# A change to a kernel

A Trainium2 kernel in raw Bass. Each change is traced through the code before it is run; then its result is given, and at the end why.

## The inputs

From the reference program:

~~~python
kernel_name = 'mk_lm_tower_d1_tok_ids512_r4_99c064'
~~~

The reference program's inputs, by name, type and shape:

~~~text
x: int32 [4, 512]
L0_tok_W: float32 [128, 50257]
L0_attn_A: float32 [128, 128]
L0_attn_B: float32 [128, 128]
L0_attn_C: float32 [128, 128]
L0_attn_Wg: float32 [128, 128]
L0_attn_bg: float32 [128]
L0_attn_Wo: float32 [128, 128]
L0_attn_bo: float32 [128]
L0_ffn_gate_w: float32 [8, 128]
L0_ffn_w1: float32 [8, 512, 128]
L0_ffn_w2: float32 [8, 128, 512]
L0_ffn_w3: float32 [8, 512, 128]
L0_ffn_sw1: float32 [512, 128]
L0_ffn_sw2: float32 [128, 512]
~~~

## The kernel

This version passes the check below. Parts that the changes do not touch are left out, as marked.

~~~python
from contextlib import ExitStack
import numpy as np
import concourse.bass as bass
from concourse import mybir
P = 128
BATCH, SEQ = 4, 512
EXPERTS, INNER = 8, 512
CHUNK = 16
CHUNKS = SEQ // CHUNK
WARM = 40
MEET = 5
COLS = CHUNKS * BATCH
PADK = -(-WARM // CHUNK)
XB = PADK + CHUNKS
XW = BATCH * XB
STEPS = WARM + CHUNK
MAIN = (1 + WARM) * COLS
ROWS = BATCH * SEQ
TILES = ROWS // P
GROUPS = TILES // 4
GC = 4 * P
PPP = 2
PAIRS = TILES // 2
PC = 2 * P
MAX_STEP = 32
HIGH_STEP = MAX_STEP + 6
FIRST_TILE = -WARM % CHUNK
IC = INNER // P
PARTS = 8
UPS = 4
WEIGHTS = 6
BLOCKS = TILES + EXPERTS - 1
RING = 4
SLOTS = 20
BESIDE = 4
INVERT_AT = 0
FEW = BLOCKS // RING * RING
X_SCALE = 2.0 ** 8
EPS = 1e-5
TOL = 2.0 ** -18
F32 = mybir.dt.float32
I32 = mybir.dt.int32
F16 = mybir.dt.float16
ALU = mybir.AluOpType
ACT = mybir.ActivationFunctionType
AX = mybir.AxisListType
C_IDENT, C_RANK, C_ONES, C_REV, C_CARRY, C_BLOCK, C_POW = 0, 128, 256, 384, 512, 640, 824
C_END = 840
C_LANE, C_NTH, C_ROW, C_SPARE, C_LATE = 0, 128, 151, 167, 190
def shape_constants():
    c = np.zeros((P, C_END), np.float32)
    j = np.arange(P)
    c[:, C_IDENT:C_IDENT + P] = np.eye(P)
    c[:, C_RANK:C_RANK + P] = -(j[:, None] >= j[None, :]).astype(np.float32)
    c[:, C_ONES:C_ONES + P] = 1.0
    c[:, C_REV:C_REV + P] = np.tile(EXPERTS - np.arange(EXPERTS), TILES)
    c[:, C_CARRY:C_CARRY + P] = np.tile(np.arange(TILES) > 0, EXPERTS)
    c[:, C_BLOCK:C_BLOCK + BLOCKS * EXPERTS] = np.repeat(np.arange(BLOCKS), EXPERTS)
    c[:, C_POW:C_POW + TILES] = -0.5
    return c
def index_constants():
    c = np.zeros((P, C_LATE), np.float32)
    q, t, k = np.arange(P)[:, None], np.arange(TILES)[None, :], np.arange(BLOCKS)[None, :]
    c[:, C_LANE:C_LANE + P] = np.arange(P)
    c[:, C_NTH:C_NTH + BLOCKS] = k
    c[:, C_ROW:C_ROW + TILES] = q * TILES + t + 1
    c[:, C_SPARE:C_SPARE + BLOCKS] = ROWS + k * P + q + 1
    return c
def build(nc, tok, consts, places, emb, sq, bg, bo, gate, w1, w3, w2, sw1, sw2, out, x_rows):
    with ExitStack() as ctx:
        def sb(name, shape, dt=F32):
            return ctx.enter_context(nc.sbuf_tensor(name, shape, dt))
        def sem(name):
            return ctx.enter_context(nc.semaphore(name))
        bank = [ctx.enter_context(nc.psum_tensor(f"bank{i}", [P, 512], F32)) for i in range(8)]
        turned = (bank[4], bank[7])
        tok_sb = sb("tok_sb", [P, TILES], I32)
        cst = sb("cst", [P, C_END])
        late = sb("late", [P, C_LATE])
        sq_sb = sb("sq_sb", [P, 6, P])
        bg_sb = sb("bg_sb", [P, 1])
        half_bg = sb("half_bg", [P, 1])
# ... lines 83 to 94 left out
        scale_i, unscale_i = (sb(n, [P, WEIGHTS], I32) for n in ("scale_i", "unscale_i"))
        factor = sb("factor", [P, 6])
        inv_w1w3, inv_w1w3w2, inv_sw = (sb(n, [P, 1]) for n in ("inv_w1w3", "inv_w1w3w2", "inv_sw"))
        ident16 = sb("ident16", [P, P], F16)
        w1_sb = sb("w1_sb", [P, EXPERTS * INNER])
        w3_sb = sb("w3_sb", [P, EXPERTS * INNER])
        w2_sb = sb("w2_sb", [P, EXPERTS * INNER])
        sw1_sb = sb("sw1_sb", [P, INNER])
        sw2_sb = sb("sw2_sb", [P, INNER])
        ident = cst[:, C_IDENT:C_IDENT + P]
# ... lines 105 to 121 left out
        wgc = sb("wgc", [P, P])
        gate_t = sb("gate_t", [P, 2, PC])
        gated = sb("gated", [P, 2, PC])
        attn_out = sb("attn_out", [P, TILES, P])
        stats2 = sb("stats2", [P, TILES, 6])
        meanvar2 = sb("meanvar2", [P, TILES, 2])
        vareps2 = sb("vareps2", [P, TILES])
        rstd2 = sb("rstd2", [P, TILES])
        norm2 = sb("norm2", [P, 4, P])
        rows = sb("rows", [P, TILES, 2 * P], F16)
        x_ffn = sb("x_ffn", [P, 2, TILES * P], F16)
        ET = EXPERTS * TILES
        logits = sb("logits", [P, ET])
# ... lines 135 to 159 left out
        lane_hot = w1_sb[:, 2 * INNER:2 * INNER + TILES * P // 2].bitcast(F16).rearrange("q (t p) -> q t p", p=P)
        act_hi, act_lo = (w[:, 0:TILES * P * IC // 2].bitcast(F16).rearrange("i (g n j) -> i g n j", g=GROUPS, n=IC)
                          for w in (states, w3_sb))
        xblk_beside = sb("xblk", [P, BESIDE, 2 * P], F16)
        xblk_under = w1_sb[:, 4 * INNER:].bitcast(F16).rearrange("q (k d) -> q k d", d=2 * P)
        def xblk(k):
            v = k % SLOTS
            return xblk_beside[:, v, :] if v < BESIDE else xblk_under[:, v - BESIDE, :]
        xblk_t = sb("xblk_t", [P, 2, 2 * P], F16)
        silu, prod = (w3_sb[:, i * 2 * INNER:(i + 1) * 2 * INNER].rearrange("i (u j) -> i u j", u=2) for i in range(2))
        out_part = sb("out_part", [P, 2, P])
        prod_hi, prod_lo = (w1_sb[:, i * INNER:(i + 1) * INNER].bitcast(F16).rearrange("i (u j) -> i u j", u=2)
                            for i in range(2))
        out_blk = [sb(f"out_blk{i}", [P, P]) for i in range(RING)]
        tok_in, small_in = sem("tok_in"), sem("small_in")
        w_in = [sem(f"w_in{j}") for j in range(3 * PARTS)]
        max_ready, max_turned, diag_ready, max_spread, scales_ready, ident16_ready = (
            sem(n) for n in ("max_ready", "max_turned", "diag_ready", "max_spread", "scales_ready", "ident16_ready"))
        w_high, sh_split, w_split = sem("w_high"), sem("sh_split"), sem("w_split")
        sh_weights_in = sem("sh_weights_in")
        late_in = sem("late_in")
# ... lines 181 to 188 left out
        wgc_done, wgc_ready, c_done, wg_done, tanh_ready, gated_ready, wo_done, attn_ready = (
            sem(n) for n in ("wgc_done", "wgc_ready", "c_done", "wg_done", "tanh_ready", "gated_ready", "wo_done",
                             "attn_ready"))
        var2_ready, rstd2_ready, rows_ready, rows_turned, xffn_ready, logits_done = (
            sem(n) for n in ("var2_ready", "rstd2_ready", "rows_ready", "rows_turned", "xffn_ready", "logits_done"))
        norm2_ready, rows_high = sem("norm2_ready"), sem("rows_high")
        onehot_ready, counts_done, hots_ready, inverse_done, index_ready, experts_ready = (
            sem(n) for n in ("onehot_ready", "counts_done", "hots_ready", "inverse_done", "index_ready",
                             "experts_ready"))
        x_stored = sem("x_stored")
        up_done, gelu_done, act_high, down_done, base_ready, base_stored = (
            sem(n) for n in ("up_done", "gelu_done", "act_high", "down_done", "base_ready", "base_stored"))
        act_low = sem("act_low")
        xblk_in = [sem(f"xblk_in{k}") for k in range(BLOCKS)]
        out_stored = [sem(f"out_stored{i}") for i in range(RING)]
        blk_turned, xt_ready, h_done, silu_ready, prod_ready = (
            sem(n) for n in ("blk_turned", "xt_ready", "h_done", "silu_ready", "prod_ready"))
        prod_turned, prod_high, prod_low, y_done, part_ready, outb_ready = (
            sem(n) for n in ("prod_turned", "prod_high", "prod_low", "y_done", "part_ready", "outb_ready"))
        block = ctx.enter_context(nc.Block())
        def pipelined(eng, body, lag):
            eng.wait_ge(experts_ready, 1)
            few = eng.value_load(few_blocks[0:1, 0:1], min_val=0, max_val=1)
            for k in range(FEW - 1):
                body(k, k % RING, k, BLOCKS)
            for is_few, end in ((0, BLOCKS), (1, FEW)):
                with eng.If(few == is_few):
                    for k in range(FEW - 1, end + lag):
                        body(k, k % RING, k, end)
        def pair_tiles(n):
            t = (FIRST_TILE + 2 * n) % TILES
            return (t, t + 1)
        def part(j):
            width = EXPERTS * INNER // PARTS
            return slice(j % PARTS * width, (j % PARTS + 1) * width)
        def ts4(n):
            return slice(n % 2 * 2, n % 2 * 2 + 2)
        def ring_count(k, v):
            return (k - v) * (16 // RING) + 16
        x_at = x_in[:].rearrange("h (p b k) -> h p b k", p=CHUNK, b=BATCH)
        by_batch = lambda ap: ap.rearrange("h (b c) -> h b c", b=BATCH)
        scale, unscale = scale_i[:].bitcast(F32), unscale_i[:].bitcast(F32)
        silu_in, prod_scale, y_unscale, gelu_in, act_scale, base_unscale = (factor[:, i:i + 1] for i in range(6))
        @block.sync
        def _(sp):
            def per_tile(rows_of, g):
                return rows_of.rearrange("(q t) d -> q t d", t=TILES)[:, 4 * g:4 * g + 4, :]
            sp.dma_start(tok_sb[:], tok).then_inc(tok_in, 16)
            sp.dma_start(cst[:], consts).then_inc(small_in, 16)
            sp.dma_start(sq_sb[:], sq).then_inc(small_in, 16)
            sp.dma_start(bg_sb[:], bg).then_inc(small_in, 16)
            sp.dma_start(bo_sb[:], bo.to_broadcast([P, P])).then_inc(small_in, 16)
            sp.dma_start(gate_sb[:], gate).then_inc(small_in, 16)
            sp.wait_ge(gathered[0], 32)
            sp.dma_start(sw1_sb[:], sw1).then_inc(sh_weights_in, 16)
            sp.dma_start(sw2_sb[:], sw2).then_inc(sh_weights_in, 16)
            for j in range(3 * PARTS):
                if 1 + j < PAIRS:
                    sp.wait_ge(gathered[1 + j], 32)
                w_sb, w = ((w1_sb, w1), (w3_sb, w3), (w2_sb, w2))[j // PARTS]
                sp.dma_start(w_sb[:, part(j)], w[:, part(j)]).then_inc(w_in[j], 16)
            sp.dma_start(late[:], places).then_inc(late_in, 16)
            for g in range(GROUPS):
                sp.wait_ge(rows_ready, 2 * g + 2)
                sp.dma_start(per_tile(x_rows, g), rows[:, 4 * g:4 * g + 4, :]).then_inc(x_stored, 16)
            for g in range(GROUPS):
                sp.wait_ge(base_ready, g + 1)
                sp.dma_start(per_tile(out[0:ROWS, :], g), attn_out[:, 4 * g:4 * g + 4, :]).then_inc(base_stored, 16)
            sp.wait_ge(base_stored, 16 * GROUPS)
        @block.gpsimd
        def _(pool):
            pool.wait_ge(tok_in, 16)
            for n in range(PAIRS + 2):
                if n < PAIRS:
# ... lines 263 to 266 left out
                if n >= 2:
                    t0 = pair_tiles(n - 2)[0]
                    if n == 2:
                        pool.wait_ge(small_in, 80)
                    pool.wait_ge(var_ready, n - 1)
                    pool.tensor_tensor(rstd[:, t0:t0 + 2], vareps[:, t0:t0 + 2], cst[:, C_POW:C_POW + 2], ALU.pow
                                       ).then_inc(rstd_ready, 1)
            pool.wait_ge(norm_ready, TILES)
            for g in range(GROUPS):
                ts = slice(4 * g, 4 * g + 4)
                pool.tensor_tensor(emb_rows[:, ts, :], emb_rows[:, ts, :],
                                   bo_sb[:].unsqueeze(1).to_broadcast([P, 4, P]), ALU.add).then_inc(resid_ready, 1)
            for s in range(PAIRS + 1):
                if s < PAIRS:
                    ts = slice(2 * s, 2 * s + 2)
                    pool.wait_ge(var2_ready, s + 1)
                    pool.tensor_tensor(rstd2[:, ts], vareps2[:, ts], cst[:, C_POW:C_POW + 2], ALU.pow
                                       ).then_inc(rstd2_ready, 1)
                if s >= 1:
                    n = s - 1
                    ts = slice(2 * n, 2 * n + 2)
                    pool.wait_ge(rows_high, n + 1)
                    pool.tensor_tensor(rows[:, ts, P:2 * P], norm2[:, ts4(n), :], rows[:, ts, 0:P], ALU.subtract
                                       ).then_inc(rows_ready, 1)
            pool.wait_ge(x_stored, 16 * GROUPS)
            pool.wait_ge(w_split, 1)
            pool.wait_ge(inverse_done, 1)
            pool.wait_ge(index_ready, 1)
            def take_block(k):
                if k >= SLOTS:
                    pool.wait_ge(blk_turned, k - SLOTS + 1)
                pool.indirect_dma_start(out=xblk(k), out_offset=None, in_=x_rows,
                                        in_offset=bass.IndirectOffsetOnAxis(ap=row_in[:, k:k + 1], axis=0),
                                        ).then_inc(xblk_in[k], 16)
            def add_block(k):
                pool.wait_ge(outb_ready, k + 1)
                pool.indirect_dma_start(out=out, out_offset=bass.IndirectOffsetOnAxis(ap=row_of[:, k:k + 1], axis=0),
                                        in_=out_blk[k % RING][:], in_offset=None, compute_op=ALU.add
                                        ).then_inc(out_stored[k % RING], 16)
# ... lines 306 to 323 left out
        def _(pe):
            pe.wait_ge(small_in, 80)
            pe.matmul(bank[4][:, 0:P], c_nat, wgt, start=True, stop=True).then_inc(wgc_done, 1)
            def turn_pair(n):
                if n >= 2:
                    pe.wait_ge(x_ready, n - 1)
                for i in range(2):
                    pe.wait_ge(norm_ready, 2 * n + i + 1)
                    mm = pe.transpose(bank[2 + n % 2][:, i * P:(i + 1) * P], norm_rows[:, n % 2 * 2 + i, :], ident)
                mm.then_inc(norm_turned, 1)
# ... lines 334 to 359 left out
            with pe.If(ok == 0):
                pe.wait_ge(state_ready, 1 + STEPS)
                with pe.Fori(0, CHUNKS) as c:
                    for p in range(CHUNK):
                        pre = bank[p % 2][:, 0:BATCH]
                        pe.matmul(pre.unsqueeze(2), bt, x_at[:, p, :, bass.ds(c + PADK, 1)], start=True, stop=False)
                        pe.wait_ge(seq_state, c * CHUNK + (p + 1))
                        pe.matmul(pre, at, piece[:, (p - 1) % CHUNK, :], start=False, stop=True).then_inc(seq_pre, 1)
                pe.wait_ge(seq_kept, CHUNKS)
            pe.wait_ge(wgc_ready, 1)
            pe.wait_ge(ident16_ready, 1)
            pe.wait_ge(sh_split, 3)
            pe.wait_ge(state_ready, 1 + STEPS)
            def kept(n):
                return states[:, MAIN + n * PC:MAIN + (n + 1) * PC]
            def gate(n):
                if n >= 2:
                    pe.wait_ge(tanh_ready, n - 1)
                pe.matmul(bank[2 + n % 2][:, 0:PC], wgc[:], kept(n), start=True, stop=True).then_inc(wg_done, 1)
            halves = ((0, 0), (0, 1), (1, 0))
            def up(n):
                g, i = divmod(n, IC)
                if n >= UPS:
                    pe.wait_ge(act_low, n - UPS + 1)
                for j, (a, b) in enumerate(halves):
                    mm = pe.matmul(ups[n % UPS][:], sw1_hl[:, a, i * P:(i + 1) * P], x_ffn[:, b, g * GC:(g + 1) * GC],
                                   start=(j == 0), stop=(j == 2))
                mm.then_inc(up_done, 1)
            gate(0)
            for s in range(PAIRS + 5):
# ... lines 390 to 396 left out
                if 0 <= s - 1 < PAIRS:
# ... lines 398 to 401 left out
                    for i in range(2):
                        mm = pe.matmul(bank[4 + n % 2][:, i * P:(i + 1) * P], gated[:, n % 2, i * P:(i + 1) * P], wot,
                                       start=True, stop=True)
                    mm.then_inc(wo_done, 1)
                if 0 <= s - 4 < PAIRS:
                    n = s - 4
                    if n >= 1:
                        pe.wait_ge(xffn_ready, n)
                    pe.wait_ge(rows_ready, n + 1)
                    for h in range(2):
                        for i in range(2):
                            mm = pe.transpose(bank[6][:].bitcast(F16)[:, (2 * h + i) * P:(2 * h + i + 1) * P],
                                              rows[:, 2 * n + i, h * P:(h + 1) * P], ident16[:])
                    mm.then_inc(rows_turned, 1)
                if 0 <= s - 5 < PAIRS:
                    n = s - 5
                    pe.wait_ge(xffn_ready, n + 1)
                    for t in range(2 * n, 2 * n + 2):
                        for h in range(2):
# ... lines 421 to 451 left out
            for m in range(TILES):
# ... lines 453 to 455 left out
                if m == INVERT_AT:
                    pe.wait_ge(hots_ready, 1)
                    for t in range(TILES):
                        mm = pe.matmul(bank[4][:, 0:BLOCKS], lane_hot[:, t, :], nth_row[:, t, :],
                                       start=(t == 0), stop=(t == TILES - 1))
                    mm.then_inc(inverse_done, 1)
            pe.wait_ge(w_split, 3)
            pe.wait_ge(experts_ready, 1)
            pe.wait_ge(base_ready, GROUPS - 1)
            def turn_block(k, v, static):
                pe.wait_ge(xblk_in[k], 16)
                if static is None or static >= 1:
                    pe.wait_ge(xt_ready, k)
                for h in range(2):
                    mm = pe.transpose(bank[5][:].bitcast(F16)[:, h * P:(h + 1) * P], xblk(k)[:, h * P:(h + 1) * P],
                                      ident16[:])
                mm.then_inc(blk_turned, 1)
            expert_of = [pe.alloc_register(f"expert_of{v}") for v in range(RING)]
            def load_expert(k, v):
                pe.reg_load(expert_of[v], block_expert[0:1, bass.ds(k, 1)])
            def step(k, v, static, end):
                live = lambda d: static is None or 0 <= static - d < end
                u = v % 2
                if live(0):
                    e = pe.snap(expert_of[v], min_val=0, max_val=EXPERTS - 1)
                    pe.wait_ge(xt_ready, k + 1)
                    if static == 1:
                        pe.wait_ge(base_ready, GROUPS)
                    if static is None or static >= 2:
                        pe.wait_ge(prod_ready, k - 1)
                    for w_hl, hb in ((w1_hl, bank[u]), (w3_hl, bank[2 + u])):
                        w = w_hl[:].rearrange("d h c -> d (h c)")
                        for j, (a, b) in enumerate(halves):
                            mm = pe.matmul(hb[:], xblk_t[:, u, b * P:(b + 1) * P],
                                           w[:, bass.ds(e * INNER + a * EXPERTS * INNER, INNER)],
                                           start=(j == 0), stop=(j == 2))
                        mm.then_inc(h_done, 1)
                if live(-1):
                    load_expert(k + 1, (v + 1) % RING)
                    turn_block(k + 1, (v + 1) % RING, None if static is None else static + 1)
                if live(1):
                    pe.wait_ge(prod_ready, k)
                    if static is None or static >= 3:
                        pe.wait_ge(prod_low, k - 2)
                    for i in range(IC):
                        mm = pe.transpose(turned[1 - u][:, i * P:(i + 1) * P], prod[:, 1 - u, i * P:(i + 1) * P], ident)
                    mm.then_inc(prod_turned, 1)
                if live(2):
                    e2 = pe.snap(expert_of[(v - 2) % RING], min_val=0, max_val=EXPERTS - 1)
                    pe.wait_ge(prod_low, k - 1)
                    if static is None or static >= 3:
                        pe.wait_ge(outb_ready, k - 2)
                    w = w2_hl[:].rearrange("i c h d -> i (c h d)")
                    for i in range(IC):
                        at_i = e2 * (2 * INNER) + 2 * i * P
                        for a, width in ((0, 2 * P), (1, P)) if i == 0 else ((1, P), (0, 2 * P)):
                            mm = pe.matmul(bank[6][:, 0:width], (prod_hi, prod_lo)[a][:, u, i * P:(i + 1) * P],
                                           w[:, bass.ds(at_i, width)],
                                           start=(i == 0 and a == 0), stop=(i == IC - 1 and a == 0))
                    mm.then_inc(y_done, 1)
            load_expert(0, 0)
            turn_block(0, 0, 0)
            pipelined(pe, step, 2)
        @block.scalar
        def _(act):
# ... lines 521 to 538 left out
            with act.If(ok == 0):
                with act.Fori(0, CHUNKS) as c:
                    for p in range(CHUNK):
                        act.wait_ge(seq_pre, c * CHUNK + (p + 1))
                        act.activation(piece[:, p, :], bank[p % 2][:, 0:BATCH], ACT.Tanh).then_inc(seq_state, 1)
                    act.wait_ge(seq_state, c * CHUNK + (CHUNK + 1))
                    act.activation(states[:, MAIN:].rearrange("h (p b c) -> h p b c", p=CHUNK, b=BATCH)[:, :, :, bass.ds(c, 1)],
                                   piece[:].unsqueeze(3), ACT.Copy).then_inc(seq_kept, 1)
                    act.wait_ge(seq_kept, c + 1)
            act.wait_ge(bg_ready, 1)
            def gate(n):
                act.wait_ge(wg_done, n + 1)
                if n >= 2:
                    act.wait_ge(gated_ready, n - 1)
                act.activation(gate_t[:, n % 2, :], bank[2 + n % 2][:, 0:PC], ACT.Tanh, bias=half_bg[:, 0:1], scale=0.5
                               ).then_inc(tanh_ready, 1)
            def shared(n):
                if n < GROUPS * IC:
                    act.wait_ge(up_done, n + 1)
                    act.activation(ups[n % UPS][:], ups[n % UPS][:], ACT.Gelu, scale=gelu_in).then_inc(gelu_done, 1)
                if n >= 1:
                    m = n - 1
                    g, i = divmod(m, IC)
                    act.wait_ge(gelu_done, m + 1)
                    act.activation(act_hi[:, g, i, :], ups[m % UPS][:], ACT.Copy, scale=act_scale
                                   ).then_inc(act_high, 1)
            gate(0)
            for s in range(PAIRS + 4):
                if s + 1 < PAIRS:
                    gate(s + 1)
                if 0 <= s - 2 < PAIRS:
                    n = s - 2
                    act.wait_ge(norm2_ready, 2 * n + 2)
                    act.activation(rows[:, 2 * n:2 * n + 2, 0:P], norm2[:, ts4(n), :], ACT.Copy).then_inc(rows_high, 1)
                if s >= 4:
                    n = s - 4
                    act.wait_ge(rows_turned, n + 1)
                    act.activation(x_ffn[:, :, n * PC:(n + 1) * PC],
                                   bank[6][:].bitcast(F16)[:, 0:2 * PC].rearrange("d (h c) -> d h c", h=2), ACT.Copy
                                   ).then_inc(xffn_ready, 1)
                if s == PAIRS:
                    act.wait_ge(w_split, 1)
                    shared(0)
            for n in range(1, GROUPS * IC + 1):
                shared(n)
            def take_turned(k, u):
                act.wait_ge(blk_turned, k + 1)
                act.activation(xblk_t[:, u, :], bank[5][:].bitcast(F16)[:, 0:2 * P], ACT.Copy).then_inc(xt_ready, 1)
            def step(k, v, static, end):
                live = lambda d: static is None or 0 <= static - d < end
                u = v % 2
                if live(0):
                    act.wait_ge(h_done, k * 2 + 1)
                    if static is None or static >= 2:
                        act.wait_ge(prod_ready, k - 1)
                    act.activation(silu[:, u, :], bank[u][:], ACT.Silu, scale=silu_in).then_inc(silu_ready, 1)
                if live(-1):
                    take_turned(k + 1, 1 - u)
                if live(1):
                    act.wait_ge(prod_turned, k)
                    if static is None or static >= 3:
                        act.wait_ge(y_done, k - 2)
                    act.activation(prod_hi[:, 1 - u, :], turned[1 - u][:], ACT.Copy).then_inc(prod_high, 1)
            take_turned(0, 0)
            pipelined(act, step, 1)
        @block.vector
        def _(dve):
            n_step = [0]
            def then_wait(ins):
                n_step[0] += 1
                ins.then_inc(dve_step, 1)
                dve.wait_ge(dve_step, n_step[0])
            dve.memset(states[:, 0:COLS], 0.0).then_inc(state_ready, 1)
            dve.memset(piece[:, CHUNK - 1, :], 0.0).then_inc(seq_state, 1)
            dve.memset(x_at[:, :, :, 0:PADK], 0.0).then_inc(pads_zero, 1)
            dve.wait_ge(small_in, 80)
            dve.tensor_scalar(half_bg[:], bg_sb[:], 0.5, None, ALU.mult).then_inc(bg_ready, 1)
            dve.tensor_copy(ident16[:], ident).then_inc(ident16_ready, 1)
            def statistics(src, st, mv, ve, tiles, ready, unit=1.0):
                for t in tiles:
                    ins = dve.bn_stats(st[:, t, :], src[:, t, :])
                then_wait(ins)
                for t in tiles:
                    ins = dve.bn_aggr(mv[:, t, :], st[:, t, :])
                then_wait(ins)
                ts = slice(tiles[0], tiles[-1] + 1)
                dve.tensor_scalar(ve[:, ts], mv[:, ts, 1], EPS, unit, ALU.add, ALU.mult).then_inc(ready, 1)
            def normalise(dst, src, mv, rs, tiles, n, ready):
                for i, t in enumerate(tiles):
                    dve.tensor_scalar(dst[:, n % 2 * 2 + i, :], src[:, t, :], mv[:, t, 0:1], rs[:, t:t + 1],
                                      ALU.subtract, ALU.mult).then_inc(ready, 1)
            def greatest(out_col, src):
                return dve.tensor_reduce(out_col, src, AX.X, ALU.max, apply_absolute_value=True)
            def greatest_part(j):
                dve.wait_ge(w_in[j], 16)
                return greatest(part_max[:, j // PARTS, j % PARTS:j % PARTS + 1],
                                (w1_sb, w3_sb, w2_sb)[j // PARTS][:, part(j)])
# ... lines 636 to 683 left out
            def low_part(lo, hi, w, c, j):
                dve.wait_ge(w_high, (c - 1) * EXPERTS + j + 1)
                ins = dve.scalar_tensor_tensor(out=lo, in0=w, scalar=scale[:, c:c + 1], in1=hi,
                                               op0=ALU.mult, op1=ALU.subtract)
                if j == EXPERTS - 1:
                    ins.then_inc(w_split, 1)
            def w3_low(j):
                cols = slice(j * INNER, (j + 1) * INNER)
                low_part(w3_hl[:, 1, cols], w3_hl[:, 0, cols], w3_sb[:, cols], 1, j)
            def w2_low(j):
                chunks = slice(j * IC, (j + 1) * IC)
                low_part(w2_hl[:, chunks, 1, :], w2_hl[:, chunks, 0, :],
                         w2_sb[:, j * INNER:(j + 1) * INNER].rearrange("i (c d) -> i c d", d=P), 2, j)
# ... lines 697 to 699 left out
            dve.wait_ge(state_ready, 1 + STEPS - MEET)
            then_wait(dve.tensor_tensor(diff[:], met[:, :, 1:CHUNKS], last[:, :, 0:CHUNKS - 1], ALU.subtract))
            then_wait(dve.tensor_tensor(diff2[:], diff[:], diff[:], ALU.mult))
            then_wait(dve.tensor_scalar(close[:], diff2[:], TOL * TOL, None, ALU.is_le))
# ... lines 704 to 706 left out
            dve.tensor_copy(agree_i[:], agree[:]).then_inc(agree_ready, 1)
            for j in range(EXPERTS - 4, EXPERTS):
                w3_low(j)
            for s in range(PAIRS + 2):
                if s < PAIRS:
                    n = s
                    dve.wait_ge(tanh_ready, n + 1)
                    dve.wait_ge(c_done, n + 1)
                    if n >= 2:
                        dve.wait_ge(wo_done, n - 1)
                    dve.scalar_tensor_tensor(out=gated[:, n % 2, :], in0=gate_t[:, n % 2, :], scalar=1.0,
                                             in1=bank[n % 2][:, 0:PC], op0=ALU.add, op1=ALU.mult).then_inc(gated_ready, 1)
                if 0 <= s - 1 < PAIRS:
                    n = s - 1
# ... lines 721 to 726 left out
                                             ).then_inc(attn_ready, 1)
                if 0 <= s - 2 < PAIRS:
                    n = s - 2
                    dve.wait_ge(rstd2_ready, n + 1)
                    if n >= 2:
                        dve.wait_ge(rows_ready, n - 1)
                    normalise(norm2, attn_out, meanvar2, rstd2, (2 * n, 2 * n + 1), n, norm2_ready)
                if 0 <= s - 1 < PAIRS:
                    n = s - 1
                    dve.wait_ge(attn_ready, n + 1)
                    statistics(attn_out, stats2, meanvar2, vareps2, (2 * n, 2 * n + 1), var2_ready, X_SCALE ** -2)
            def act_low_half(n):
                g, i = divmod(n, IC)
                dve.wait_ge(act_high, n + 1)
                dve.scalar_tensor_tensor(out=act_lo[:, g, i, :], in0=ups[n % UPS][:], scalar=act_scale,
                                         in1=act_hi[:, g, i, :], op0=ALU.mult, op1=ALU.subtract
                                         ).then_inc(act_low, 1)
# ... lines 744 to 802 left out
            def take_down(g):
                ts = slice(4 * g, 4 * g + 4)
                dve.wait_ge(down_done, g + 1)
                dve.scalar_tensor_tensor(out=attn_out[:, ts, :],
                                         in0=bank[2 + g % 2][:].rearrange("q (t d) -> q t d", t=4),
                                         scalar=base_unscale, in1=attn_out[:, ts, :], op0=ALU.mult, op1=ALU.add
                                         ).then_inc(base_ready, 1)
# ... lines 810 to 812 left out
                    w2_low(n - 5)
                if n == 3 * IC - 1:
                    take_down(0)
            for g in range(1, GROUPS):
                take_down(g)
            def step(k, v, static, end):
                live = lambda d: static is None or 0 <= static - d < end
                u, w = v % 2, (v - 2) % RING
                if live(0):
                    dve.wait_ge(silu_ready, k + 1)
                    dve.wait_ge(h_done, k * 2 + 2)
                    if static is None or static >= 2:
                        dve.wait_ge(prod_turned, k - 1)
                    dve.scalar_tensor_tensor(out=prod[:, u, :], in0=bank[2 + u][:], scalar=prod_scale, in1=silu[:, u, :],
                                             op0=ALU.mult, op1=ALU.mult).then_inc(prod_ready, 1)
                def out_first():
                    dve.wait_ge(y_done, k - 1)
                    dve.tensor_scalar(out_part[:, u, :], bank[6][:, P:2 * P], y_unscale, None, ALU.mult
                                      ).then_inc(part_ready, 1)
                def low_half():
                    dve.wait_ge(prod_high, k)
                    dve.tensor_tensor(prod_lo[:, 1 - u, :], turned[1 - u][:], prod_hi[:, 1 - u, :], ALU.subtract
                                      ).then_inc(prod_low, 1)
                if live(2) and live(0):
                    out_first()
                if live(1):
                    low_half()
                if live(2):
                    if not live(0):
                        out_first()
                    dve.wait_ge(part_ready, k - 1)
                    if static is None or static - 2 >= RING:
                        dve.wait_ge(out_stored[w], ring_count(k - 2 - RING, w))
                    dve.scalar_tensor_tensor(out=out_blk[w][:], in0=bank[6][:, 0:P], scalar=y_unscale,
                                             in1=out_part[:, u, :], op0=ALU.mult, op1=ALU.add).then_inc(outb_ready, 1)
            pipelined(dve, step, 2)
_ARGS = ("tok", "consts", "places", "emb", "sq", "bg", "bo", "gate", "w1", "w3", "w2", "sw1", "sw2")
def kernel(x, L0_tok_W, L0_attn_A, L0_attn_B, L0_attn_C, L0_attn_Wg, L0_attn_bg, L0_attn_Wo, L0_attn_bo,
# ... lines 851 to 871 left out
    aps = [nc.dram_tensor(n, arrays[n].shape, mybir.dt.from_np(arrays[n].dtype), kind="ExternalInput").ap()
           for n in _ARGS]
    out = nc.dram_tensor("out", (ROWS + BLOCKS * P, P), F32, kind="ExternalOutput").ap()
    x_rows = nc.dram_tensor("x_rows", (ROWS, 2 * P), F16).ap()
    build(nc, *aps, out, x_rows)
    got = run_bass_kernel_spmd(nc, [arrays], core_ids=[0])
    return got.results[0]["out"][0:ROWS].reshape(BATCH, SEQ, P)
~~~

## The check

Each version is built for the chip and then run in the instruction-level simulator with its race detector on. The run must end, and the outputs must be finite and agree with the reference within bounds. A version can fail by a data race, a semaphore race, a deadlock, NaN or inf, wrong values, a read of memory that it has not written, or a refusal by the build. The simulator fills memory that was never written with NaN and refuses most reads of bytes that still belong to an earlier tile. The race detector takes semaphore waits and drains, with what follows from them, as order. Queue order serves between TensorE's matmuls and transposes, except in the row-tile case below; on another engine it does not order a compute instruction's write after an earlier compute instruction's read, whatever the distance. It also counts as data races, when nothing orders them, two engines on one PSUM bank and 32-partition quadrant, reads included; two matmuls from different row tiles of one tiling mode into one bank and quadrant; and two Pool instructions in which different Q7 cores both read or both write the same 16 partitions, the cores being counted from each operand's start partition. A wait on an engine's compute instruction covers its earlier compute instructions. Most reads of SBUF or PSUM bytes last written under another tensor's name are refused, padding included.

## Change 1, to the kernel above

~~~diff
--- before.py
+++ after.py
@@ -95,7 +95,6 @@
         scale_i, unscale_i = (sb(n, [P, WEIGHTS], I32) for n in ("scale_i", "unscale_i"))
         factor = sb("factor", [P, 6])
         inv_w1w3, inv_w1w3w2, inv_sw = (sb(n, [P, 1]) for n in ("inv_w1w3", "inv_w1w3w2", "inv_sw"))
-        ident16 = sb("ident16", [P, P], F16)
         w1_sb = sb("w1_sb", [P, EXPERTS * INNER])
         w3_sb = sb("w3_sb", [P, EXPERTS * INNER])
         w2_sb = sb("w2_sb", [P, EXPERTS * INNER])
@@ -127,8 +126,8 @@
         meanvar2 = sb("meanvar2", [P, TILES, 2])
         vareps2 = sb("vareps2", [P, TILES])
         rstd2 = sb("rstd2", [P, TILES])
-        norm2 = sb("norm2", [P, 4, P])
-        rows = sb("rows", [P, TILES, 2 * P], F16)
+        shift2 = sb("shift2", [P, TILES])
+        norm2 = sb("norm2", [P, TILES, P])
         x_ffn = sb("x_ffn", [P, 2, TILES * P], F16)
         ET = EXPERTS * TILES
         logits = sb("logits", [P, ET])
@@ -160,12 +159,12 @@
         lane_hot = w1_sb[:, 2 * INNER:2 * INNER + TILES * P // 2].bitcast(F16).rearrange("q (t p) -> q t p", p=P)
         act_hi, act_lo = (w[:, 0:TILES * P * IC // 2].bitcast(F16).rearrange("i (g n j) -> i g n j", g=GROUPS, n=IC)
                           for w in (states, w3_sb))
-        xblk_beside = sb("xblk", [P, BESIDE, 2 * P], F16)
-        xblk_under = w1_sb[:, 4 * INNER:].bitcast(F16).rearrange("q (k d) -> q k d", d=2 * P)
+        xblk_beside = sb("xblk", [P, BESIDE, P])
+        xblk_under = w1_sb[:, 4 * INNER:].rearrange("q (k d) -> q k d", d=P)
         def xblk(k):
             v = k % SLOTS
             return xblk_beside[:, v, :] if v < BESIDE else xblk_under[:, v - BESIDE, :]
-        xblk_t = sb("xblk_t", [P, 2, 2 * P], F16)
+        xblk_t = sb("xblk_t", [P, 3, 2 * P], F16)
         silu, prod = (w3_sb[:, i * 2 * INNER:(i + 1) * 2 * INNER].rearrange("i (u j) -> i u j", u=2) for i in range(2))
         out_part = sb("out_part", [P, 2, P])
         prod_hi, prod_lo = (w1_sb[:, i * INNER:(i + 1) * INNER].bitcast(F16).rearrange("i (u j) -> i u j", u=2)
@@ -173,8 +172,8 @@
         out_blk = [sb(f"out_blk{i}", [P, P]) for i in range(RING)]
         tok_in, small_in = sem("tok_in"), sem("small_in")
         w_in = [sem(f"w_in{j}") for j in range(3 * PARTS)]
-        max_ready, max_turned, diag_ready, max_spread, scales_ready, ident16_ready = (
-            sem(n) for n in ("max_ready", "max_turned", "diag_ready", "max_spread", "scales_ready", "ident16_ready"))
+        max_ready, max_turned, diag_ready, max_spread, scales_ready = (
+            sem(n) for n in ("max_ready", "max_turned", "diag_ready", "max_spread", "scales_ready"))
         w_high, sh_split, w_split = sem("w_high"), sem("sh_split"), sem("w_split")
         sh_weights_in = sem("sh_weights_in")
         late_in = sem("late_in")
@@ -189,9 +188,9 @@
         wgc_done, wgc_ready, c_done, wg_done, tanh_ready, gated_ready, wo_done, attn_ready = (
             sem(n) for n in ("wgc_done", "wgc_ready", "c_done", "wg_done", "tanh_ready", "gated_ready", "wo_done",
                              "attn_ready"))
-        var2_ready, rstd2_ready, rows_ready, rows_turned, xffn_ready, logits_done = (
-            sem(n) for n in ("var2_ready", "rstd2_ready", "rows_ready", "rows_turned", "xffn_ready", "logits_done"))
-        norm2_ready, rows_high = sem("norm2_ready"), sem("rows_high")
+        var2_ready, rstd2_ready, shift2_ready, norm2_ready, rows_turned, xffn_high, xffn_ready, logits_done = (
+            sem(n) for n in ("var2_ready", "rstd2_ready", "shift2_ready", "norm2_ready", "rows_turned", "xffn_high",
+                             "xffn_ready", "logits_done"))
         onehot_ready, counts_done, hots_ready, inverse_done, index_ready, experts_ready = (
             sem(n) for n in ("onehot_ready", "counts_done", "hots_ready", "inverse_done", "index_ready",
                              "experts_ready"))
@@ -201,19 +200,19 @@
         act_low = sem("act_low")
         xblk_in = [sem(f"xblk_in{k}") for k in range(BLOCKS)]
         out_stored = [sem(f"out_stored{i}") for i in range(RING)]
-        blk_turned, xt_ready, h_done, silu_ready, prod_ready = (
-            sem(n) for n in ("blk_turned", "xt_ready", "h_done", "silu_ready", "prod_ready"))
+        blk_turned, xt_high, xt_ready, h_done, silu_ready, prod_ready = (
+            sem(n) for n in ("blk_turned", "xt_high", "xt_ready", "h_done", "silu_ready", "prod_ready"))
         prod_turned, prod_high, prod_low, y_done, part_ready, outb_ready = (
             sem(n) for n in ("prod_turned", "prod_high", "prod_low", "y_done", "part_ready", "outb_ready"))
         block = ctx.enter_context(nc.Block())
         def pipelined(eng, body, lag):
             eng.wait_ge(experts_ready, 1)
             few = eng.value_load(few_blocks[0:1, 0:1], min_val=0, max_val=1)
-            for k in range(FEW - 1):
+            for k in range(FEW - 2):
                 body(k, k % RING, k, BLOCKS)
             for is_few, end in ((0, BLOCKS), (1, FEW)):
                 with eng.If(few == is_few):
-                    for k in range(FEW - 1, end + lag):
+                    for k in range(FEW - 2, end + lag):
                         body(k, k % RING, k, end)
         def pair_tiles(n):
             t = (FIRST_TILE + 2 * n) % TILES
@@ -221,8 +220,8 @@
         def part(j):
             width = EXPERTS * INNER // PARTS
             return slice(j % PARTS * width, (j % PARTS + 1) * width)
-        def ts4(n):
-            return slice(n % 2 * 2, n % 2 * 2 + 2)
+        def half(n):
+            return slice(n % 2 * PC, (n % 2 + 1) * PC)
         def ring_count(k, v):
             return (k - v) * (16 // RING) + 16
         x_at = x_in[:].rearrange("h (p b k) -> h p b k", p=CHUNK, b=BATCH)
@@ -249,8 +248,8 @@
                 sp.dma_start(w_sb[:, part(j)], w[:, part(j)]).then_inc(w_in[j], 16)
             sp.dma_start(late[:], places).then_inc(late_in, 16)
             for g in range(GROUPS):
-                sp.wait_ge(rows_ready, 2 * g + 2)
-                sp.dma_start(per_tile(x_rows, g), rows[:, 4 * g:4 * g + 4, :]).then_inc(x_stored, 16)
+                sp.wait_ge(norm2_ready, 4 * g + 4)
+                sp.dma_start(per_tile(x_rows, g), norm2[:, 4 * g:4 * g + 4, :]).then_inc(x_stored, 16)
             for g in range(GROUPS):
                 sp.wait_ge(base_ready, g + 1)
                 sp.dma_start(per_tile(out[0:ROWS, :], g), attn_out[:, 4 * g:4 * g + 4, :]).then_inc(base_stored, 16)
@@ -276,18 +275,11 @@
                 ts = slice(4 * g, 4 * g + 4)
                 pool.tensor_tensor(emb_rows[:, ts, :], emb_rows[:, ts, :],
                                    bo_sb[:].unsqueeze(1).to_broadcast([P, 4, P]), ALU.add).then_inc(resid_ready, 1)
-            for s in range(PAIRS + 1):
-                if s < PAIRS:
-                    ts = slice(2 * s, 2 * s + 2)
-                    pool.wait_ge(var2_ready, s + 1)
-                    pool.tensor_tensor(rstd2[:, ts], vareps2[:, ts], cst[:, C_POW:C_POW + 2], ALU.pow
-                                       ).then_inc(rstd2_ready, 1)
-                if s >= 1:
-                    n = s - 1
-                    ts = slice(2 * n, 2 * n + 2)
-                    pool.wait_ge(rows_high, n + 1)
-                    pool.tensor_tensor(rows[:, ts, P:2 * P], norm2[:, ts4(n), :], rows[:, ts, 0:P], ALU.subtract
-                                       ).then_inc(rows_ready, 1)
+            for n in range(PAIRS):
+                ts = slice(2 * n, 2 * n + 2)
+                pool.wait_ge(var2_ready, n + 1)
+                pool.tensor_tensor(rstd2[:, ts], vareps2[:, ts], cst[:, C_POW:C_POW + 2], ALU.pow
+                                   ).then_inc(rstd2_ready, 1)
             pool.wait_ge(x_stored, 16 * GROUPS)
             pool.wait_ge(w_split, 1)
             pool.wait_ge(inverse_done, 1)
@@ -367,7 +359,6 @@
                         pe.matmul(pre, at, piece[:, (p - 1) % CHUNK, :], start=False, stop=True).then_inc(seq_pre, 1)
                 pe.wait_ge(seq_kept, CHUNKS)
             pe.wait_ge(wgc_ready, 1)
-            pe.wait_ge(ident16_ready, 1)
             pe.wait_ge(sh_split, 3)
             pe.wait_ge(state_ready, 1 + STEPS)
             def kept(n):
@@ -403,15 +394,13 @@
                         mm = pe.matmul(bank[4 + n % 2][:, i * P:(i + 1) * P], gated[:, n % 2, i * P:(i + 1) * P], wot,
                                        start=True, stop=True)
                     mm.then_inc(wo_done, 1)
-                if 0 <= s - 4 < PAIRS:
-                    n = s - 4
-                    if n >= 1:
-                        pe.wait_ge(xffn_ready, n)
-                    pe.wait_ge(rows_ready, n + 1)
-                    for h in range(2):
-                        for i in range(2):
-                            mm = pe.transpose(bank[6][:].bitcast(F16)[:, (2 * h + i) * P:(2 * h + i + 1) * P],
-                                              rows[:, 2 * n + i, h * P:(h + 1) * P], ident16[:])
+                if 0 <= s - 3 < PAIRS:
+                    n = s - 3
+                    if n >= 2:
+                        pe.wait_ge(xffn_ready, n - 1)
+                    pe.wait_ge(norm2_ready, 2 * n + 2)
+                    for i in range(2):
+                        mm = pe.transpose(bank[6][:, (n % 2 * 2 + i) * P:(n % 2 * 2 + i + 1) * P], norm2[:, 2 * n + i, :], ident)
                     mm.then_inc(rows_turned, 1)
                 if 0 <= s - 5 < PAIRS:
                     n = s - 5
@@ -462,14 +451,11 @@
             pe.wait_ge(w_split, 3)
             pe.wait_ge(experts_ready, 1)
             pe.wait_ge(base_ready, GROUPS - 1)
-            def turn_block(k, v, static):
+            def turn_block(k):
                 pe.wait_ge(xblk_in[k], 16)
-                if static is None or static >= 1:
+                if k >= 1:
                     pe.wait_ge(xt_ready, k)
-                for h in range(2):
-                    mm = pe.transpose(bank[5][:].bitcast(F16)[:, h * P:(h + 1) * P], xblk(k)[:, h * P:(h + 1) * P],
-                                      ident16[:])
-                mm.then_inc(blk_turned, 1)
+                pe.transpose(bank[5][:, 0:P], xblk(k), ident).then_inc(blk_turned, 1)
             expert_of = [pe.alloc_register(f"expert_of{v}") for v in range(RING)]
             def load_expert(k, v):
                 pe.reg_load(expert_of[v], block_expert[0:1, bass.ds(k, 1)])
@@ -486,13 +472,14 @@
                     for w_hl, hb in ((w1_hl, bank[u]), (w3_hl, bank[2 + u])):
                         w = w_hl[:].rearrange("d h c -> d (h c)")
                         for j, (a, b) in enumerate(halves):
-                            mm = pe.matmul(hb[:], xblk_t[:, u, b * P:(b + 1) * P],
+                            mm = pe.matmul(hb[:], xblk_t[:, k % 3, b * P:(b + 1) * P],
                                            w[:, bass.ds(e * INNER + a * EXPERTS * INNER, INNER)],
                                            start=(j == 0), stop=(j == 2))
                         mm.then_inc(h_done, 1)
                 if live(-1):
                     load_expert(k + 1, (v + 1) % RING)
-                    turn_block(k + 1, (v + 1) % RING, None if static is None else static + 1)
+                if live(-2):
+                    turn_block(k + 2)
                 if live(1):
                     pe.wait_ge(prod_ready, k)
                     if static is None or static >= 3:
@@ -514,7 +501,8 @@
                                            start=(i == 0 and a == 0), stop=(i == IC - 1 and a == 0))
                     mm.then_inc(y_done, 1)
             load_expert(0, 0)
-            turn_block(0, 0, 0)
+            turn_block(0)
+            turn_block(1)
             pipelined(pe, step, 2)
         @block.scalar
         def _(act):
@@ -564,26 +552,27 @@
                                    ).then_inc(act_high, 1)
             gate(0)
             for s in range(PAIRS + 4):
+                if s >= 4:
+                    n = s - 4
+                    act.wait_ge(rows_turned, n + 1)
+                    act.activation(x_ffn[:, 0, n * PC:(n + 1) * PC], bank[6][:, half(n)], ACT.Copy).then_inc(xffn_high, 1)
                 if s + 1 < PAIRS:
                     gate(s + 1)
                 if 0 <= s - 2 < PAIRS:
                     n = s - 2
-                    act.wait_ge(norm2_ready, 2 * n + 2)
-                    act.activation(rows[:, 2 * n:2 * n + 2, 0:P], norm2[:, ts4(n), :], ACT.Copy).then_inc(rows_high, 1)
-                if s >= 4:
-                    n = s - 4
-                    act.wait_ge(rows_turned, n + 1)
-                    act.activation(x_ffn[:, :, n * PC:(n + 1) * PC],
-                                   bank[6][:].bitcast(F16)[:, 0:2 * PC].rearrange("d (h c) -> d h c", h=2), ACT.Copy
-                                   ).then_inc(xffn_ready, 1)
-                if s == PAIRS:
-                    act.wait_ge(w_split, 1)
-                    shared(0)
+                    act.wait_ge(shift2_ready, n + 1)
+                    for t in range(2 * n, 2 * n + 2):
+                        act.activation(norm2[:, t, :], attn_out[:, t, :], ACT.Identity, bias=shift2[:, t:t + 1],
+                                       scale=rstd2[:, t:t + 1]).then_inc(norm2_ready, 1)
+            act.wait_ge(w_split, 1)
+            shared(0)
             for n in range(1, GROUPS * IC + 1):
                 shared(n)
-            def take_turned(k, u):
+            def take_turned(k):
                 act.wait_ge(blk_turned, k + 1)
-                act.activation(xblk_t[:, u, :], bank[5][:].bitcast(F16)[:, 0:2 * P], ACT.Copy).then_inc(xt_ready, 1)
+                if k >= 3:
+                    act.wait_ge(h_done, 2 * (k - 3) + 2)
+                act.activation(xblk_t[:, k % 3, 0:P], bank[5][:, 0:P], ACT.Copy).then_inc(xt_high, 1)
             def step(k, v, static, end):
                 live = lambda d: static is None or 0 <= static - d < end
                 u = v % 2
@@ -592,14 +581,15 @@
                     if static is None or static >= 2:
                         act.wait_ge(prod_ready, k - 1)
                     act.activation(silu[:, u, :], bank[u][:], ACT.Silu, scale=silu_in).then_inc(silu_ready, 1)
-                if live(-1):
-                    take_turned(k + 1, 1 - u)
+                if live(-2):
+                    take_turned(k + 2)
                 if live(1):
                     act.wait_ge(prod_turned, k)
                     if static is None or static >= 3:
                         act.wait_ge(y_done, k - 2)
                     act.activation(prod_hi[:, 1 - u, :], turned[1 - u][:], ACT.Copy).then_inc(prod_high, 1)
-            take_turned(0, 0)
+            take_turned(0)
+            take_turned(1)
             pipelined(act, step, 1)
         @block.vector
         def _(dve):
@@ -613,7 +603,6 @@
             dve.memset(x_at[:, :, :, 0:PADK], 0.0).then_inc(pads_zero, 1)
             dve.wait_ge(small_in, 80)
             dve.tensor_scalar(half_bg[:], bg_sb[:], 0.5, None, ALU.mult).then_inc(bg_ready, 1)
-            dve.tensor_copy(ident16[:], ident).then_inc(ident16_ready, 1)
             def statistics(src, st, mv, ve, tiles, ready, unit=1.0):
                 for t in tiles:
                     ins = dve.bn_stats(st[:, t, :], src[:, t, :])
@@ -707,7 +696,7 @@
             dve.tensor_copy(agree_i[:], agree[:]).then_inc(agree_ready, 1)
             for j in range(EXPERTS - 4, EXPERTS):
                 w3_low(j)
-            for s in range(PAIRS + 2):
+            for s in range(PAIRS + 4):
                 if s < PAIRS:
                     n = s
                     dve.wait_ge(tanh_ready, n + 1)
@@ -727,14 +716,19 @@
                                              ).then_inc(attn_ready, 1)
                 if 0 <= s - 2 < PAIRS:
                     n = s - 2
+                    ts = slice(2 * n, 2 * n + 2)
                     dve.wait_ge(rstd2_ready, n + 1)
-                    if n >= 2:
-                        dve.wait_ge(rows_ready, n - 1)
-                    normalise(norm2, attn_out, meanvar2, rstd2, (2 * n, 2 * n + 1), n, norm2_ready)
+                    dve.scalar_tensor_tensor(out=shift2[:, ts], in0=meanvar2[:, ts, 0], scalar=-1.0, in1=rstd2[:, ts],
+                                             op0=ALU.mult, op1=ALU.mult).then_inc(shift2_ready, 1)
                 if 0 <= s - 1 < PAIRS:
                     n = s - 1
                     dve.wait_ge(attn_ready, n + 1)
                     statistics(attn_out, stats2, meanvar2, vareps2, (2 * n, 2 * n + 1), var2_ready, X_SCALE ** -2)
+                if 0 <= s - 4 < PAIRS:
+                    n = s - 4
+                    dve.wait_ge(xffn_high, n + 1)
+                    dve.tensor_tensor(x_ffn[:, 1, n * PC:(n + 1) * PC], bank[6][:, half(n)],
+                                      x_ffn[:, 0, n * PC:(n + 1) * PC], ALU.subtract).then_inc(xffn_ready, 1)
             def act_low_half(n):
                 g, i = divmod(n, IC)
                 dve.wait_ge(act_high, n + 1)
@@ -813,8 +807,14 @@
                     w2_low(n - 5)
                 if n == 3 * IC - 1:
                     take_down(0)
+            def turned_low(k):
+                dve.wait_ge(xt_high, k + 1)
+                dve.tensor_tensor(xblk_t[:, k % 3, P:2 * P], bank[5][:, 0:P], xblk_t[:, k % 3, 0:P], ALU.subtract
+                                  ).then_inc(xt_ready, 1)
             for g in range(1, GROUPS):
                 take_down(g)
+            turned_low(0)
+            turned_low(1)
             def step(k, v, static, end):
                 live = lambda d: static is None or 0 <= static - d < end
                 u, w = v % 2, (v - 2) % RING
@@ -825,6 +825,8 @@
                         dve.wait_ge(prod_turned, k - 1)
                     dve.scalar_tensor_tensor(out=prod[:, u, :], in0=bank[2 + u][:], scalar=prod_scale, in1=silu[:, u, :],
                                              op0=ALU.mult, op1=ALU.mult).then_inc(prod_ready, 1)
+                if live(-2):
+                    turned_low(k + 2)
                 def out_first():
                     dve.wait_ge(y_done, k - 1)
                     dve.tensor_scalar(out_part[:, u, :], bank[6][:, P:2 * P], y_unscale, None, ALU.mult
@@ -872,7 +874,7 @@
     aps = [nc.dram_tensor(n, arrays[n].shape, mybir.dt.from_np(arrays[n].dtype), kind="ExternalInput").ap()
            for n in _ARGS]
     out = nc.dram_tensor("out", (ROWS + BLOCKS * P, P), F32, kind="ExternalOutput").ap()
-    x_rows = nc.dram_tensor("x_rows", (ROWS, 2 * P), F16).ap()
+    x_rows = nc.dram_tensor("x_rows", (ROWS, P), F32).ap()
     build(nc, *aps, out, x_rows)
     got = run_bass_kernel_spmd(nc, [arrays], core_ids=[0])
     return got.results[0]["out"][0:ROWS].reshape(BATCH, SEQ, P)
~~~

### Trace

1. Inventory of the diff, in order.
- `ident16` (SBUF) is dropped, with its semaphore, its DVE copy and PE's wait.
- `shift2` [P,16] is new; `norm2` grows to [P,16,P] fp32; `rows` goes.
- `xblk_beside` and `xblk_under` become fp32, and `xblk_t` gets 3 slots.
- Semaphores: `rows_ready` and `rows_high` go; `shift2_ready`, `xffn_high` and `xt_high` come.
- `pipelined` splits at `FEW - 2`; `ts4` becomes `half`.
- SP stores `norm2` after `norm2_ready` 4g+4. Pool keeps only the pow.
- PE transposes pair n in fp32 into half n%2 of `bank[6]`, at `s - 3`. Blocks turn two ahead, through `bank[5]`.
- ACT normalises into `norm2`, copies `bank[6]` to the high half of `x_ffn`, and copies `bank[5]` to `xblk_t`; `shared(0)` moves after the loop.
- DVE makes `shift2`, the low half of `x_ffn` (reading `bank[6]`) and `turned_low` (reading `bank[5]`).
- DRAM `x_rows` becomes fp32 [ROWS, P].

2. Space per partition. `rows` frees 8192 bytes and `ident16` 256. `norm2` adds 6144, `xblk_t` 512 and `shift2` 64. Usage shrinks. `xblk_under` has 2048 fp32 columns, which is 16 slots of 128, matching `SLOTS - BESIDE` = 16. Nothing here refuses the build.

3. Operands of the new normalisation. DVE computes `shift2 = -mean * rstd` after `rstd2_ready` n+1, and the mean was finished under `then_wait`. ACT waits `shift2_ready` n+1, which also covers Pool's `rstd2` through DVE's wait. Both `[P,1]` pointer operands are legal on ACT, and `norm2` is written before SP or PE reads it. That path is sound.

4. Does the staged loop deadlock? For pair 0: DVE s=1 raises `var2_ready` 1, Pool raises `rstd2_ready` 1, DVE s=2 raises `shift2_ready` 1, ACT s=2 brings `norm2_ready` to 2, PE s=3 transposes and raises `rows_turned` 1. ACT s=4 copies, DVE s=4 subtracts and raises `xffn_ready` 1, and PE s=5 takes the logits. ACT's copy at s=4 precedes `gate(5)`, whose result PE and DVE need only afterwards. The PE lines at 390 to 396 and 398 to 401 are left out; by the printed gate, PE's `gate(4)` would need `tanh_ready` 3, from ACT s=1. No printed cycle appears.

5. `bank[6]` use. PE's transpose of pair n is guarded by
`if n >= 2: pe.wait_ge(xffn_ready, n - 1)` and `pe.wait_ge(norm2_ready, 2 * n + 2)`.
`xffn_ready` n-1 means that pairs up to n-2 have been read out. Pair n-1 may still be unread. Its columns are disjoint: pair n-1 is in `half(n-1)`, pair n in the other 256 columns. Yet 512 fp32 columns are one 2 KiB bank, and both accesses span all 128 partitions. The Trainium skill's PSUM page says that a TensorE write and a ScalarE or VectorE read on one bank and quadrant collide even at disjoint columns, with no arbitration. So the question is whether anything else orders PE's pair n after ACT's and DVE's reads of pair n-1.

6. Order from `norm2_ready`. ACT writes `norm2` of pair n at its s = n+2. In the same iteration, earlier, it copied pair n-2. Its copy of pair n-1 comes at s = n+3, after the normalisation that PE waits for. So `norm2_ready` 2n+2 does not cover that copy.

7. First trip, n=1. PE has no `xffn_ready` wait. PE s=3 transposes pair 0 and raises `rows_turned` to 1; PE s=4 transposes pair 1 on `norm2_ready` 4, which ACT raises at s=3. ACT s=4 begins with the copy of pair 0 from `bank[6][:, 0:256]`, released by `rows_turned` 1. PE's write to columns 256 to 511 and this read have no wait between them on printed lines. The output projection at PE s=4 is for pair 3; its `gated` comes from DVE s=3, before DVE's low half of pair 0 at s=4.

8. Could an unprinted wait of PE close it? The last trip helps, as PE's gates have run out by then (pairs 0 to 7). For n=7, PE s=10: the projection branch `0 <= s - 1 < PAIRS` is false since s-1 = 9, so lines 398 to 401 do not run. Printed waits are `xffn_ready` 6 (pairs 0 to 5) and `norm2_ready` 16 (ACT s=9). The logits at PE s=9 waited only `xffn_ready` 5. ACT's copy of pair 6 is its first act at s=10, released by `rows_turned` 7 from PE s=9. DVE's subtract of pair 6 follows at DVE s=10. Nothing printed orders either read against PE's transpose of pair 7. Lines 390 to 396 remain unseen, but they were not touched and cannot name the new `xffn_high`; a wait there on `xffn_ready` is not shown.

9. ACT against DVE on the same bank. DVE's subtract for pair n-1 reads `bank[6]` after `xffn_high` n. ACT's copy for pair n waits only `rows_turned` n+1, and PE's transpose for it needs just pair n-2 finished. So ACT's read for pair n can overlap DVE's read for pair n-1. Reads count too, as the PSUM page states that ScalarE read with VectorE read collides. This is a second unordered pair, and it does not involve PE's unseen lines except through `rows_turned`.

10. The block phase, by contrast. `turn_block(k)` waits `xt_ready` k, which DVE raises after its own read of `bank[5]`; ACT's read precedes it through `xt_high`. So `bank[5]` has one user at a time. `xblk_t` slot k%3 is rewritten by ACT after `h_done` 2(k-3)+2, both product groups of block k-3. For k=3 that is 2. DVE's low write follows `xt_high`. This phase closes.

11. The tail split. The common steps run k = 0 to 17, so `live(-2)` reaches block 19, below FEW = 20. At k=18 each branch uses its own end: 20 is turned only for end = 23. Slot reuse, `pool.wait_ge(blk_turned, k - SLOTS + 1)`, gives 1 for k=20, still right.

12. Weighing. The block pipeline, shapes and counts hold. The two-half use of `bank[6]` treats columns as independent while the hazard is per bank and quadrant. PE's transpose of pair n lacks order with the ACT and DVE reads of pair n-1, and ACT's read of pair n lacks order with DVE's read of pair n-1. These occur in the first loop after the scan, before the block phase, and a detector that takes waits as order should report them. The expected failure is a data race, of the PSUM bank kind.

Verdict before the run: it fails with a data race (chance of passing: 5 in 100).

### Result

The version failed with a data race.

~~~text
PsumBankConflict: PSUM bank conflict (core 0): PE WRITE(bank6) and the earlier Activation READ(bank6) both use PSUM bank 6, partitions 0-31, and nothing orders them: the earlier instruction is Activation instruction #82 and engine PE is only synchronized with Activation instructions through #81.
Prior Instruction I-3389 : ACT Activation wait:S[rows_turned]>=1 out=[dt.float16@x_ffn_set:[[4096, 128], [1, 256]]] in=[dt.float32@bank6_set:[[512, 128], [1, 256]], 0, 1, 0] func=ActivationFunctionType.Copy  update:S[xffn_high]++1
Current Instruction I-879 :  PE Matmult wait:S[norm2_ready]>=4 out=[dt.float32@bank6_set+256:[[512, 128], [1, 128]]] in=[dt.float32@cst_set:[[840, 128], [1, 128]], dt.float32@norm2_set+256:[[2048, 128], [1, 128]]] start_tensor_calc=True stop_tensor_calc=True is_transpose=True tile_size=(128, 128) tile_position=(0, 0) 
~~~

## Trying a fix

Steps 5 and 7 found it: PE's pair 1 write at `bank6_set+256`, after `norm2_ready` 4, is unordered with Activation #82, pair 0's read after `rows_turned` 1; PE's order ends at #81. PE must await every earlier low half, which also orders step 9's readers.

~~~diff
--- before.py
+++ after.py
@@ -397,6 +397,6 @@
                 if 0 <= s - 3 < PAIRS:
                     n = s - 3
-                    if n >= 2:
-                        pe.wait_ge(xffn_ready, n - 1)
+                    if n >= 1:
+                        pe.wait_ge(xffn_ready, n)
                     pe.wait_ge(norm2_ready, 2 * n + 2)
                     for i in range(2):
~~~

`xffn_ready` n follows DVE's read of pair n-1, which follows ACT's through `xffn_high`; `rows_turned` then carries that order to ACT. PE at s = n+3 awaits DVE's last work of that trip, whose projection and gate inputs PE likely issues earlier, so no cycle appears. The main risks are a left-out order and Pool's unseen gathers, since PE now asks for block 20 at step 18. The printed counts close, so passing is expected. Chance of passing: 84 in 100.

The patched version passed the check.

The pass confirms that PE's wait on `xffn_ready` n closes the reported conflict and adds no deadlock, though it was not run on a chip. The forecast had guessed at the order in left-out lines. The patch cures the fault but gives up the overlap of one pair's transposes with the reads of the previous pair, so alternating column halves gain nothing. The wait is needed because both halves share `bank[6]`; separate banks would need less.

## Why change 1 failed

The rule that decides is on the Trainium skill's PSUM page: order between engines is needed per bank and quadrant, not per column, and 512 fp32 columns are one 2 KiB bank. Before the change, `if n >= 1` with `pe.wait_ge(xffn_ready, n)` let only one pair into the bank.

On a chip the hazard is real whenever the two overlap: the page reports `PSUM_COLLISION`, status 1004 and wrong read data. That overlap was not run.

The trace in hindsight. Steps 5 and 7 decided it, and both hold. Steps 4 and 8 left open what lines 390 to 396 hold; the message settles that for n=1 nothing there orders the two. The second pair in step 9, ACT's read of pair n against DVE's read of pair n-1, is not named by the message. It follows from the printed waits, as far as they go; in the patched version `rows_turned` n+1 comes after `xffn_ready` n, which orders it too.

To carry over. When a PSUM buffer is double-buffered and its wait is loosened by one trip, check that the two halves lie in different banks or quadrants: disjoint columns of one bank and quadrant still need order between engines, reads included.
